# A change to a kernel

A Trainium2 kernel in raw Bass. Each change is traced through the code before it is run; then its result is given, and at the end why.

## The inputs

From the reference program:

~~~python
kernel_name = 'mk_recurrent_d1_jaxref_r8_2f67fb'
~~~

The reference program's inputs, by name, type and shape:

~~~text
L0_attn_x: float32 [4, 512, 128]
L0_attn_W_dkv: float32 [128, 32]
L0_attn_W_uk: float32 [32, 512]
L0_attn_W_uv: float32 [32, 512]
L0_attn_W_dq: float32 [128, 64]
L0_attn_W_uq: float32 [64, 512]
L0_attn_W_qr: float32 [64, 256]
L0_attn_W_kr: float32 [128, 32]
L0_attn_W_out: float32 [512, 128]
L0_attn_idx_wq: float32 [128, 256]
L0_attn_idx_wk: float32 [128, 64]
L0_attn_idx_w: float32 [4]
L0_attn_raw_delta: float32 [16]
L0_ffn_wqkv: float32 [2, 128, 1536]
L0_ffn_q_scale: float32 [2, 64]
L0_ffn_k_scale: float32 [2, 64]
L0_ffn_wo: float32 [2, 512, 128]
L0_ffn_ln_g: float32 [2, 128]
L0_ffn_ln_b: float32 [2, 128]
L0_ffn_w1: float32 [2, 128, 682]
L0_ffn_b1: float32 [2, 682]
L0_ffn_w2: float32 [2, 341, 128]
L0_ffn_b2: float32 [2, 128]
~~~

## The kernel

This version passes the check below. Parts that the changes do not touch are left out, as marked.

~~~python
from contextlib import ExitStack
import numpy as np
import concourse.bass as bass
from concourse import mybir
B, L, D = 4, 512, 128
P = 128
TILES = L // P
WIN = 64
NW_T = P // WIN
CKV, CQ, ROPE, HALF = 32, 64, 32, 16
HEADS, DH = 8, 64
IDX_HEADS = 4
TOPK = 96
FAR = TOPK - WIN
LAYERS = 2
INNER = HEADS * DH
HID = 341
HCH = [(0, 128), (128, 128), (256, HID - 256)]
PAIRS = HEADS // 2
SLOTS = 2 * WIN
SCALE = float((DH + ROPE) ** -0.5)
# ... lines 22 to 28 stand in the diff
    def add(self, name, width):
        self.at[name] = (self.n, self.n + width)
# ... lines 31 to 42 stand in the diff
        r.add(name, width)
    w = Columns()
    for name, width in (("dkv4", 128), ("dq", CQ), ("kr4", 128), ("kr4p", 128), ("idxq", IDX_HEADS * DH),
                        ("idxk2", 128), ("qr", 256), ("qrp", 256), ("qkv", LAYERS * 3 * INNER),
                        ("rot", LAYERS * 2 * INNER), ("wo", LAYERS * 4 * D), ("w1", LAYERS * 2 * HID),
                        ("w2", LAYERS * 3 * D), ("qks", LAYERS * 4), ("lng", LAYERS), ("lnb", LAYERS),
                        ("b1a", LAYERS * 3), ("b1g", LAYERS * 3), ("b2", LAYERS), ("idxw", IDX_HEADS),
# ... lines 50 to 52 left out
    for name, width in (("uqT", HEADS * CQ), ("ukT", HEADS * CKV), ("uvT", HEADS * CKV), ("out", HEADS * D)):
        s.add(name, width)
    return c, r, w, s
def constants():
    c, r, _, _ = layout()
    a = np.zeros((P, c.n), np.float32)
    def put(name, v):
# ... lines 60 to 66 stand in the diff
    half = np.arange(0, DH, 2, dtype=np.float32)
    inv = (1.0 / np.float32(10000.0) ** (half / np.float32(DH))).astype(np.float32)
    fr = (t[:, None] * inv[None, :]).astype(np.float32).astype(np.float64)
    fr = np.concatenate([fr, fr], 1)
    base = (half.astype(np.float64) + 0.4 * DH) / (1.4 * DH)
    power = (t.astype(np.float64) - L // 2) / float(WIN // 2)
# ... lines 73 to 75 left out
    for name, f in (("cos_q", np.cos(fr) * sc * 8.0), ("sin_q", np.sin(fr) * sc * 8.0 * sg),
                    ("cos_k", np.cos(fr) / sc), ("sin_k", np.sin(fr) / sc * sg)):
        put(name, np.tile(f.T, (2, 1)))
# ... lines 79 to 93 left out
    put("mask_a0", np.where(np.where(first, s >= WIN, al), 0.0, NEG))
    put("far_mask", np.where(p[None, :] <= p[:, None], 0.0, NEG))
    j = np.arange(FAR)[None, :]
    keep = j < (p[:, None] - (WIN - 1))
    put("keep0", keep)
    put("fill0", np.where(keep, 0, WIN + j))
# ... lines 100 to 107 stand in the diff
    rc = np.zeros((32, FAR, 32))
    rs = np.zeros((32, FAR, 32))
    for i in range(HALF):
        lo, hi = i, i + HALF
        rc[lo, :, lo] = rc[hi, :, hi] = np.cos(ang[:, i])
        rs[lo, :, lo] = rs[hi, :, hi] = -np.sin(ang[:, i])
# ... lines 114 to 118 left out
class Region:
    def __init__(self, full):
        self.full, self.jobs, self.read = full, {}, None
    def start(self, pe, job, read, count):
        assert job not in self.jobs, job
        self.jobs[job] = len(self.jobs) + 1
# ... lines 125 to 130 stand in the diff
    def __init__(self, sem):
        self.x_loaded = sem("x_loaded")
        self.dve_step = sem("dve_step")
# ... lines 134 to 136 left out
        self.xn_ready = sem("xn_ready")
        self.xnT_ready = sem("xnT_ready")
# ... lines 139 to 157 stand in the diff
        self.pT_ready = sem("pT_ready")
        self.o_ready = sem("o_ready")
# ... lines 160 to 163 left out
        self.rstdh_ready = sem("rstdh_ready")
        self.hn_ready = sem("hn_ready")
# ... lines 166 to 217 left out
def project(nc, b, k, scope):
    F, U32 = mybir.dt.float32, mybir.dt.uint32
    ALU, ACT, AX = mybir.AluOpType, mybir.ActivationFunctionType, mybir.AxisListType
# ... lines 221 to 253 stand in the diff
            mm = nc.tensor.matmul
            rZ.start(pe, "xnT", a.xnT_ready, 1)
            pe.wait_ge(a.xn_ready, TILES)
            for i in range(TILES):
# ... lines 258 to 291 stand in the diff
                    at = WIN + i * P - WIN * (1 - par)
                    last = mm(k.Z[:, par, :], hT[:, at:at + P], W("qkv", l * 3 * INNER + 2 * INNER, INNER),
                              start=True, stop=True)
                last.then_inc(rZ.full, 1)
# ... lines 296 to 315 stand in the diff
                pe.wait_ge(a.pT_ready, TILES * l + i + 1)
# ... lines 317 to 323 stand in the diff
                pe.wait_ge(a.hT_ready, 2 * l + 1)
                for n in range(8):
# ... lines 326 to 339 stand in the diff
                pe.wait_ge(a.o_ready, TILES * (l + 1))
                for c in range(PAIRS):
                    last = mm(k.Ub, W("wo", (l * PAIRS + c) * D, D), oT[:, c, :], start=(c == 0), stop=(c == PAIRS - 1))
                last.then_inc(rU.full, 1)
                rX.start(pe, f"mean{l}", a.hc_ready, l + 1)
                pe.wait_ge(a.hT_ready, 2 * l + 2)
                mm(k.X[:, 0, :], C("mean_ones"), hT[:, WIN:], start=True, stop=True).then_inc(rX.full, 1)
                rY.start(pe, f"var{l}", a.lnh_ready, l + 1)
                pe.wait_ge(a.sqh_ready, l + 1)
                mm(k.Y[:, 0, :], C("mean_ones"), sq[:, 0, :], start=True, stop=True).then_inc(rY.full, 1)
                pe.wait_ge(a.hng_ready, l + 1)
                for j, (off, n) in enumerate(HCH):
# ... lines 352 to 354 left out
                    mm(reg[0:n, 1, :], W("w1", l * 2 * HID + off, n), hng[:, :], start=True, stop=True).then_inc(r.full, 1)
# ... lines 356 to 359 left out
                last.then_inc(rU.full, 1)
        @block.sync
        def _(sp):
            sp.dma_start(k.x_in[:, :, :], k.x_d[bass.ds(b, 1), :, :].rearrange("a (i p) d -> p (a i) d", p=P)).then_inc(a.x_loaded, 16)
            sp.wait_ge(a.far_idx_ready, 1)
            for g in range(GR):
                sp.dma_start(k.scratch.rearrange("r (i g t) -> g r i t", g=GR, t=32)[g],
                             k.idx_h[32 * g:32 * g + 32, :, :]).then_inc(a.far_idx_stored, 16)
# ... lines 368 to 380 stand in the diff
        def _(act):
            op = nc.scalar.activation
            act.wait_ge(a.var_ready, 1)
            op(lnv[:, :], mv[:, :, 1], ACT.Ln, bias=C("eps")).then_inc(a.lnv_ready, 1)
            act.wait_ge(a.lnv_ready, 1)
# ... lines 386 to 418 stand in the diff
                    act.wait_ge(a.o_ready, TILES * l + i - 1)
# ... lines 420 to 449 stand in the diff
                    reg, r = pair(j)
                    act.wait_ge(r.full, r.nth(f"up{l}.{j}"))
                    if j >= 2:
                        act.wait_ge(a.hid_ready, 3 * l + j - 1)
                    op(gl[0:n, j % 2, :], reg[0:n, 0, :], ACT.Gelu, bias=W("b1g", 3 * l + j, 1, rows=n)).then_inc(a.gelu_ready, 1)
# ... lines 455 to 457 left out
        def _(dve):
            ve = nc.vector
            step = [0]
            def link(ins):
                step[0] += 1
# ... lines 463 to 469 stand in the diff
            for i in range(TILES):
                link(ve.bn_stats(stats[:, i, :], k.x_in[:, i, :]))
                ins = ve.bn_aggr(mv[:, i, :], stats[:, i, :])
            ins.then_inc(a.var_ready, 1)
            dve.wait_ge(a.rstd_ready, 1)
# ... lines 475 to 503 stand in the diff
                    link(ve.tensor_tensor(idx_f[:, :], idx_f[:, :], C("fill0"), ALU.add))
                link(ve.transpose(idx_t[:, :], idx_f[:, :]))
# ... lines 506 to 538 stand in the diff
            def copy_o(l, i):
# ... lines 540 to 563 stand in the diff
                dve.wait_ge(a.x1_ready, l + 1)
# ... lines 565 to 572 stand in the diff
                    dve.wait_ge(a.gelu_ready, 3 * l + j + 1)
                    ve.scalar_tensor_tensor(hid[0:n, j, :], reg[0:n, 1, :], W("b1a", 3 * l + j, 1, rows=n),
                                            gl[0:n, j % 2, :], ALU.add, ALU.mult).then_inc(a.hid_ready, 1)
                dve.wait_ge(rU.full, rU.nth(f"down{l}"))
                ve.scalar_tensor_tensor(x2[:, 1:], k.Ub, W("b2", l, 1), x1[:, 1:], ALU.add, ALU.add).then_inc(a.x2_ready, 1)
                dve.wait_ge(a.x2_ready, l + 1)
                x, off = x2, 1
def latents(nc, b, k, scope):
    F, BF = mybir.dt.float32, mybir.dt.bfloat16
    ALU, ACT = mybir.AluOpType, mybir.ActivationFunctionType
    a, C, W = k.sems, k.C, k.W
    def sb(name, shape, dt=F):
        return k.sb(name, shape, dt, scope)
# ... lines 586 to 592 left out
    rX, rY, rZ, rW = Region(a.x_full), Region(a.y_full), Region(a.z_full), Region(a.w_full)
    rU = Region(a.u_full)
    SOFT = ("kr", "qr0", "qr1")
    def tile(i):
        return slice(i * P, (i + 1) * P)
# ... lines 598 to 603 left out
    jobs = [(k.ckvS[:, :, 1, :], [k.CX[:, :, 32 * q:32 * q + 32] for q in range(3)], "r i d")]
# ... lines 605 to 614 left out
    with nc.Block() as block:
        @block.tensor
        def _(pe):
            mm = nc.tensor.matmul
            xnT = k.xnT[:, WIN:]
            rX.start(pe, "kr", a.soft_ready, 1)
            mm(k.X[:, 0, :], W("kr4"), xnT, start=True, stop=True)
            mm(k.X[:, 1, :], W("kr4p"), xnT, start=True, stop=True).then_inc(rX.full, 1)
            rZ.start(pe, "ckv", a.cq_ready, 1)
            mm(k.Z[0:CQ, 1, :], W("dq"), xnT, start=True, stop=True)
            mm(k.Z[:, 0, :], W("dkv4"), xnT, start=True, stop=True).then_inc(rZ.full, 1)
            rW.start(pe, "ckvs", a.ckvs_ready, 1)
            for i in range(TILES):
                for w in range(NW_T):
                    at = i * P + WIN * w
                    last = mm(k.Wb[:, (NW_T * i + w) * 32:(NW_T * i + w + 1) * 32], k.xnT[:, at:at + P],
                              W("dkv4", 0, CKV), start=True, stop=True)
            last.then_inc(rW.full, 1)
            pe.wait_ge(a.cq_ready, 1)
            for c in range(2):
# ... lines 635 to 637 left out
                mm(reg[:, 1, :], W("qrp", c * P, P, rows=CQ), cqT[:, :], start=True, stop=True).then_inc(r.full, 1)
            rU.start(pe, "qc0", a.qc_ready, 1)
            mm(k.Ub, k.m1[:, 0:P], cqT[:, :], start=True, stop=True).then_inc(rU.full, 1)
            rU.start(pe, "qc1", a.qc_ready, 2)
            mm(k.Ub, k.m1[:, P:2 * P], cqT[:, :], start=True, stop=True).then_inc(rU.full, 1)
# ... lines 643 to 651 left out
        def _(act):
            op = nc.scalar.activation
            def softplus_log(n):
                reg, r = soft_region(n)
                act.wait_ge(r.full, r.nth(SOFT[n]))
# ... lines 657 to 660 left out
                op(mag[:, :, :], mag[:, :, :], ACT.Exp, scale=-1.0).then_inc(a.expn_ready, 1)
                act.wait_ge(a.expn_ready, n + 1)
                op(mag[:, :, :], mag[:, :, :], ACT.Ln, bias=1.0).then_inc(a.log_ready, 1)
            def hi(s):
                if s == 0:
                    act.wait_ge(a.ckvs_ready, 1)
                elif s <= TILES:
                    reg, r = rank_region(s - 1)
                    act.wait_ge(r.full, r.nth(f"xr{s - 1}"))
# ... lines 670 to 673 left out
                op(jobs[s][1][0], jobs[s][0], ACT.Copy).then_inc(a.hi_ready, 1)
            def mid(s):
                act.wait_ge(a.rest_ready, s + 1)
                op(jobs[s][1][1], rest_of(s), ACT.Copy).then_inc(a.mid_ready, 1)
            softplus_log(0)
            act.wait_ge(rZ.full, rZ.nth("ckv"))
# ... lines 680 to 683 left out
            op(cqT[:, :], k.Z[0:CQ, 1, :], ACT.Copy).then_inc(a.cq_ready, 1)
            softplus_log(1)
            softplus_log(2)
            for c in range(2):
                act.wait_ge(rU.full, rU.nth(f"qc{c}"))
                op(k.qcT[:, c, :], k.Ub, ACT.Copy).then_inc(a.qc_ready, 1)
# ... lines 690 to 695 left out
        def _(pool):
            tt = nc.gpsimd.tensor_tensor
            for c in range(2):
                pool.wait_ge(a.soft_ready, c + 2)
                tt(pprod[:, 0, :], soft[:, c + 1, 0, :], C("tab_b_c"), ALU.mult).then_inc(a.pool_prod, 1)
                tt(pprod[:, 1, :], soft[:, c + 1, 1, :], C("tab_b_s"), ALU.mult).then_inc(a.pool_prod, 1)
                pool.wait_ge(a.pool_prod, 2 * c + 2)
                tt(k.qrB[:, c, :], pprod[:, 0, :], pprod[:, 1, :], ALU.add).then_inc(a.qb_ready, 1)
                pool.wait_ge(a.qb_ready, c + 1)
        @block.vector
        def _(dve):
            ve = nc.vector
            step = [0]
            def link(ins):
                step[0] += 1
                ins.then_inc(a.l_step, 1)
                dve.wait_ge(a.l_step, step[0])
            def softplus(n):
                reg, r = soft_region(n)
                dve.wait_ge(a.log_ready, n + 1)
                ve.scalar_tensor_tensor(soft[:, n, :, :], reg, 0.0, mag[:, :, :], ALU.max,
                                        ALU.add).then_inc(a.soft_ready, 1)
                dve.wait_ge(a.soft_ready, n + 1)
            def rotate(dst, n, done):
                link(ve.tensor_tensor(prod[:, 0, :], soft[:, n, 0, :], C("tab_a_c"), ALU.mult))
                link(ve.tensor_tensor(prod[:, 1, :], soft[:, n, 1, :], C("tab_a_s"), ALU.mult))
                ve.tensor_tensor(dst, prod[:, 0, :], prod[:, 1, :], ALU.add).then_inc(done, 1)
            def take_hi(s):
# ... lines 724 to 726 left out
                ve.tensor_tensor(rest_of(s), jobs[s][0], jobs[s][1][0], ALU.subtract).then_inc(a.rest_ready, 1)
            def lo(s):
                dve.wait_ge(a.mid_ready, s + 1)
                ve.tensor_tensor(jobs[s][1][2], rest_of(s), jobs[s][1][1], ALU.subtract).then_inc(a.lo_ready, 1)
# ... lines 731 to 738 left out
            dve.wait_ge(rW.full, rW.nth("ckvs"))
            ve.tensor_copy(k.ckvS[:, :, :, :], k.Wb[:, 0:TILES * NW_T * 32].rearrange("p (i w d) -> p i w d", w=NW_T, d=32)).then_inc(a.ckvs_ready, 1)
# ... lines 741 to 753 left out
        def _(sp):
            sp.wait_ge(a.lo_ready, len(jobs))
# ... lines 756 to 760 left out
def attend(nc, b, k, scope):
    F, BF, FH = mybir.dt.float32, mybir.dt.bfloat16, mybir.dt.float16
    ALU, ACT, AX = mybir.AluOpType, mybir.ActivationFunctionType, mybir.AxisListType
    a, C, W = k.sems, k.C, k.W
    def sb(name, shape, dt=F):
        return k.sb(name, shape, dt, scope)
# ... lines 767 to 777 left out
    nmax, bias = sb("jmax", [P, HEADS]), sb("jbias", [P, HEADS])
    rsum, rrec = sb("jsum", [P, HEADS]), sb("jrec", [P, HEADS])
# ... lines 780 to 783 left out
    rX, rY, rZ, rW = Region(a.x_full), Region(a.y_full), Region(a.z_full), Region(a.w_full)
    O2 = k.PS[:, 6:8, :]
    def tile(i):
        return slice(i * P, (i + 1) * P)
    def quad_region(o):
        return (k.Y, rY) if o % 2 == 0 else (k.Z, rZ)
    with nc.Block() as block:
        @block.tensor
        def _(pe):
            mm = nc.tensor.matmul
            def fetch(n):
# ... lines 795 to 801 left out
                last.then_inc(rZ.full, 1)
# ... lines 803 to 807 left out
                last.then_inc(rY.full, 1)
            def local_scores(i):
                rX.start(pe, f"ls{i}", a.lmasked, i + 1)
                for h in range(HEADS):
                    c, s0 = h // 4, (h % 4) * P
                    for w in range(NW_T):
                        t0 = i * P + w * WIN
# ... lines 815 to 835 left out
                    last = nc.tensor.transpose(k.X[:, h // 4, (h % 4) * P:(h % 4 + 1) * P], SC[:, i % 2, h, 0:SLOTS], C("ident"))
                last.then_inc(rX.full, 1)
            def weigh(i):
# ... lines 839 to 851 left out
                last.then_inc(rW.full, 1)
            def project_out(i):
# ... lines 854 to 862 left out
                nc.tensor.transpose(k.X[:, 1, 0:P], fT[:, :], C("ident")).then_inc(rX.full, 1)
# ... lines 864 to 905 left out
        def _(pool):
            for i in range(TILES):
                pool.wait_ge(a.jrecip_ready, i + 1)
                nc.gpsimd.tensor_tensor(SC[:, i % 2, :, :], SC[:, i % 2, :, :],
                                        rrec[:, :].unsqueeze(2).broadcast_to([P, HEADS, J]), ALU.mult).then_inc(a.jnormed, 1)
        @block.scalar
        def _(act):
            op = nc.scalar.activation
            def keep_content(n):
                q = n % QTR
                act.wait_ge(rZ.full, rZ.nth(f"gc{n}"))
# ... lines 917 to 920 left out
            for i in range(TILES):
# ... lines 922 to 929 left out
                for h in range(HEADS):
                    last = op(SC[:, i % 2, h, :], SC[:, i % 2, h, :], ACT.Exp, bias=bias[:, h:h + 1], scale=SCALE,
                              accum_out=rsum[:, h:h + 1])
# ... lines 933 to 945 left out
            def link(ins):
                step[0] += 1
                ins.then_inc(a.d_step, 1)
                dve.wait_ge(a.d_step, step[0])
# ... lines 950 to 1013 left out
def build(nc, x_d, const_d, rot_d, weights_d, setup_d, scratch, q_scratch, out_d):
    F, BF, FH, U32 = mybir.dt.float32, mybir.dt.bfloat16, mybir.dt.float16, mybir.dt.uint32
    ALU, ACT, AX = mybir.AluOpType, mybir.ActivationFunctionType, mybir.AxisListType
    cc, rr, ww, ss = layout()
    top = ExitStack()
    with top:
        def sb(name, shape, dt=F, ctx=top):
            return ctx.enter_context(nc.sbuf_tensor(name, shape, dt))
        def sem(name):
            return top.enter_context(nc.semaphore(name))
# ... lines 1024 to 1026 left out
        istack = sb("istack_bf", [96, 32], BF)
# ... lines 1028 to 1030 left out
        xnT = sb("xnT", [P, WIN + L])
        gate = sb("gate", [P, L])
        idx_h = sb("idx_h", [P, TILES, 32], FH)
        def C(name, rows=P):
            return consts[0:rows, cc.at[name][0]:cc.at[name][1]]
        def W(name, lo=0, width=None, r0=0, rows=P):
            s = ww.at[name][0] + lo
            return wts[r0:r0 + rows, s:(ww.at[name][1] if width is None else s + width)]
        PS = top.enter_context(nc.psum_tensor("PS", [P, 8, 512], F))
        X, Y, Z, Wb, Ub = PS[:, 0:2, :], PS[:, 2:4, :], PS[:, 4:6, :], PS[:, 6, :], PS[:, 7, :]
        loaded, setup_pe, setup_act, setup_dve = (sem(n) for n in ("loaded", "setup_pe", "setup_act", "setup_dve"))
        with ExitStack() as scope:
# ... lines 1043 to 1046 left out
            def S(name, lo, width):
                s = ss.at[name][0] + lo
                return setw[0:64, s:s + width]
            with nc.Block() as block:
# ... lines 1051 to 1066 left out
                def _(act):
# ... lines 1068 to 1070 left out
                    nc.scalar.activation(sig[:, 1:2], sig[:, 0:1], ACT.Sin, bias=C("negpi"),
                                         scale=float(2 * np.pi)).then_inc(setup_act, 1)
# ... lines 1073 to 1076 left out
                    def link(ins):
                        n[0] += 1
                        ins.then_inc(setup_dve, 1)
                        dve.wait_ge(setup_dve, n[0])
                    dve.wait_ge(loaded, 64)
                    link(nc.vector.memset(xnT[:, 0:WIN], 0.0))
                    link(nc.vector.tensor_copy(istack[:, :], C("istack", 96)))
# ... lines 1084 to 1103 left out
        k.sb, k.C, k.W, k.PS, k.X, k.Y, k.Z, k.Wb, k.Ub = sb, C, W, PS, X, Y, Z, Wb, Ub
        k.x_in, k.xnT, k.gate, k.idx_h, k.istack, k.m1, k.mo, k.rot_tab = x_in, xnT, gate, idx_h, istack, m1, mo, rot_tab
# ... lines 1106 to 1134 left out
def kernel(**inputs):
# ... lines 1136 to 1140 left out
    _, _, ww, ss = layout()
# ... lines 1142 to 1152 left out
    qks = np.stack([np.concatenate([s, s]) for l in range(LAYERS)
# ... lines 1154 to 1187 left out
~~~

## The check

Each version is built for the chip and then run in the instruction-level simulator with its race detector on. The run must end, and the outputs must be finite and agree with the reference within bounds. A version can fail by a data race, a semaphore race, a deadlock, NaN or inf, wrong values, a read of memory that it has not written, or a refusal by the build. The simulator fills memory that was never written with NaN and refuses most reads of bytes that still belong to an earlier tile.

## Change 1, to the kernel above

~~~diff
--- before.py
+++ after.py
@@ -22,7 +22,6 @@
 NEG = -1.0e30
 RB = 8
 GR = P // 32
-LN_SHIFT = 24
 class Columns:
     def __init__(self):
         self.at, self.n = {}, 0
@@ -31,12 +30,12 @@
         self.n += width
 def layout():
     c = Columns()
-    for name, width in (("ident", P), ("pair_ones", P), ("mean_ones", P), ("istack", 32),
+    for name, width in (("ident", P), ("pair_ones", 2), ("mean_ones", P), ("istack", 32),
                         ("cos_q", L), ("sin_q", L), ("cos_k", L), ("sin_k", L),
                         ("tab_a_c", L), ("tab_a_s", L), ("tab_b_c", L), ("tab_b_s", L),
                         ("mask_f0", P), ("mask_f", P), ("mask_a0", P), ("mask_a", P), ("far_mask", P),
                         ("keep0", FAR), ("fill0", FAR), ("iota", TILES), ("sgn", 1), ("eps", 1),
-                        ("tiny", 1), ("shift", 1), ("negpi", 1)):
+                        ("negpi", 1)):
         c.add(name, width)
     r = Columns()
     for name, width in (("rot_c", FAR * 32), ("rot_s", FAR * 32)):
@@ -60,7 +59,7 @@
         a[:, c.at[name][0]:c.at[name][1]] = v
     p = np.arange(P)
     put("ident", np.eye(P))
-    put("pair_ones", (p[:, None] // DH == p[None, :] // DH))
+    put("pair_ones", (p[:, None] // DH == np.arange(2)[None, :]))
     put("mean_ones", 1.0 / D)
     put("istack", (p[:, None] % 32 == np.arange(32)[None, :]) & (p[:, None] < 96))
     t = np.arange(L, dtype=np.float32)
@@ -100,8 +99,6 @@
     put("iota", p[:, None] + P * np.arange(TILES)[None, :])
     put("sgn", sgn[:, None])
     put("eps", 1e-5)
-    put("tiny", 2.0 ** -62)
-    put("shift", 0.5 * LN_SHIFT * np.log(2.0))
     put("negpi", -np.pi)
     rot = np.zeros((32, r.n), np.float32)
     ang = (WIN + np.arange(FAR))[:, None] * theta[None, :]
@@ -125,6 +122,8 @@
         if self.read:
             pe.wait_ge(*self.read)
         self.read = (read, count)
+    def more(self, job):
+        self.jobs[job] = len(self.jobs) + 1
     def nth(self, job):
         return self.jobs[job]
 class Signals:
@@ -139,19 +138,20 @@
         self.qi_ready = sem("qi_ready")
         self.ki_ready = sem("ki_ready")
         self.relu_ready = sem("relu_ready")
-        self.relu_used = sem("relu_used")
         self.far_idx_ready = sem("far_idx_ready")
         self.far_idx_stored = sem("far_idx_stored")
         self.hT_ready = sem("hT_ready")
         self.sq_ready = sem("sq_ready")
-        self.ln_ready = sem("ln_ready")
+        self.root_ready = sem("root_ready")
         self.rn_ready = sem("rn_ready")
+        self.zeroed = sem("zeroed")
         self.parts_ready = sem("parts_ready")
         self.ab_ready = sem("ab_ready")
-        self.qk_ready = sem("qk_ready")
+        self.k_ready = sem("k_ready")
         self.v_ready = sem("v_ready")
         self.masked_ready = sem("masked_ready")
         self.max_ready = sem("max_ready")
+        self.nbias_ready = sem("nbias_ready")
         self.prob_ready = sem("prob_ready")
         self.recip_ready = sem("recip_ready")
         self.prob_normed = sem("prob_normed")
@@ -221,33 +221,40 @@
     a, C, W = k.sems, k.C, k.W
     def sb(name, shape, dt=F):
         return k.sb(name, shape, dt, scope)
-    xn = sb("xn", [P, TILES, D])
+    def far_width(i):
+        return WIN + P * i
+    far_at = [sum(far_width(j) for j in range(i)) for i in range(TILES + 1)]
     stats, mv, lnv, rstd = sb("stats", [P, TILES, 6]), sb("mv", [P, TILES, 2]), sb("lnv", [P, TILES]), sb("rstd", [P, TILES])
-    qiT, kiT = sb("qiT", [P, 2, L]), sb("kiT", [P, L])
-    relu = sb("relu", [P, 2, 2, L])
-    score, best = sb("score", [P, L]), sb("best", [P, FAR])
+    qiT, kiZ = sb("qiT", [P, 2, L]), sb("kiZ", [P, 2, L])
+    relu = sb("relu", [P, 2, 2, far_at[TILES]])
+    score, best = sb("score", [P, 2, L]), sb("best", [P, FAR])
     idx_u, idx_f, idx_t = sb("idx_u", [P, FAR], U32), sb("idx_f", [P, FAR]), sb("idx_t", [P, FAR])
     hT = sb("hT", [P, WIN + L])
-    sq, lnr, rn = sb("sq", [P, 2, L]), sb("lnr", [P, L]), sb("rn", [P, 2, L])
-    pa, pb, ab = sb("pa", [P, 2, L]), sb("pb", [P, 2, L]), sb("ab", [P, 2, L])
-    qT, kT = sb("qT", [P, PAIRS, L]), sb("kT", [P, PAIRS, WIN + L])
+    sq, lnr, rn = sb("sq", [P, 2, L]), sb("lnr", [P, L]), sb("rn", [P, L])
+    root, rnorm = sb("root", [P, 2, PAIRS, TILES, 2]), sb("rnorm", [P, 2, PAIRS, TILES, 2])
+    pa, pb = sb("pa", [P, 2, L]), sb("pb", [P, 2, L])
+    ab, qT, kZ = sb("ab", [P, PAIRS, L]), sb("qT", [P, PAIRS, L]), sb("kZ", [P, PAIRS, 2, WIN + L])
     v = sb("v", [P, NW_T, TILES, INNER])
-    S = sb("S", [P, 2, HEADS, SLOTS])
-    nmax, rsum, rrec = sb("nmax", [P, 2, HEADS]), sb("rsum", [P, 2, HEADS]), sb("rrec", [P, 2, HEADS])
+    S = sb("S", [P, TILES, HEADS, SLOTS])
+    nmax, nbias = sb("nmax", [P, 2, HEADS]), sb("nbias", [P, 2, HEADS])
+    rsum, rrec = sb("rsum", [P, 2, HEADS]), sb("rrec", [P, 2, HEADS])
     pT, oT = sb("pT", [P, 2, HEADS, P]), sb("oT", [P, PAIRS, L])
     x1, x2 = sb("x1", [P, 1 + L]), sb("x2", [P, 1 + L])
-    hc, hn, hng = sb("hc", [P, L]), sb("hn", [P, L]), sb("hng", [P, L])
-    gl, hid = sb("gl", [P, 2, L]), sb("hid", [P, 3, L])
+    xn = pT[:, 0, 0:TILES, :]
+    spare = S[:, :, :, :].rearrange("p i h s -> p (i h s)").rearrange("p (n t) -> p n t", t=L)
+    hc, hn, hng, gl, hid = spare[:, 0, :], spare[:, 1, :], spare[:, 2, :], spare[:, 3:5, :], spare[:, 5:8, :]
     rX, rY, rZ = Region(a.x_full), Region(a.y_full), Region(a.z_full)
     rW, rU = Region(a.w_full), Region(a.u_full)
+    rk_wide = S[:, 0:2, :, :].rearrange("p a h s -> p (a h s)").rearrange("p (c i f) -> p c i f", c=PAIRS, i=TILES)
     def pair(n):
         return (k.X, rX) if n % 2 == 0 else (k.Y, rY)
-    def place(h):
-        return (h % 2) * PAIRS + h // 2
-    def far_width(i):
-        return WIN + P * i
+    def sums(n):
+        return (k.Ub, rU) if n < PAIRS else (k.Z[:, 0, :], rZ)
+    def half(par):
+        return slice(DH * par, DH * par + DH)
     def tile(i):
         return slice(i * P, (i + 1) * P)
+    K, Q = 0, 1
     with nc.Block() as block:
         @block.tensor
         def _(pe):
@@ -258,34 +265,48 @@
                 last = nc.tensor.transpose(k.Z[:, 0, tile(i)], xn[:, i, :], C("ident"))
             last.then_inc(rZ.full, 1)
             pe.wait_ge(a.xnT_ready, 1)
+            rY.start(pe, "ki", a.ki_ready, 1)
+            mm(k.Y[:, 0, :], W("idxk2"), k.xnT[:, WIN:], start=True, stop=True).then_inc(rY.full, 1)
             rX.start(pe, "qi", a.qi_ready, 1)
             for c in range(2):
                 last = mm(k.X[:, c, :], W("idxq", c * P, P), k.xnT[:, WIN:], start=True, stop=True)
             last.then_inc(rX.full, 1)
-            rY.start(pe, "ki", a.ki_ready, 1)
-            mm(k.Y[:, 0, :], W("idxk2"), k.xnT[:, WIN:], start=True, stop=True).then_inc(rY.full, 1)
+            pe.wait_ge(a.zeroed, 1)
+            pe.wait_ge(a.ki_ready, 1)
             pe.wait_ge(a.qi_ready, 1)
-            pe.wait_ge(a.ki_ready, 1)
             for i in range(TILES):
                 for hp in range(2):
                     reg, r = pair(hp)
                     r.start(pe, f"idx{i}.{hp}", a.relu_ready, 2 * i + hp + 1)
                     for j in range(2):
-                        last = mm(reg[:, j, 0:far_width(i)], qiT[64 * j:64 * j + 64, hp, tile(i)],
-                                  kiT[64 * j:64 * j + 64, 0:far_width(i)], start=True, stop=True)
+                        last = mm(reg[:, j, 0:far_width(i)], qiT[:, hp, tile(i)], kiZ[:, j, 0:far_width(i)],
+                                  start=True, stop=True)
                     last.then_inc(r.full, 1)
             def qk(l, n):
-                c, which = n // 2, n % 2
+                c, which = n % PAIRS, 1 - n // PAIRS
                 reg, r = pair(n)
                 r.start(pe, f"qk{l}.{n}", a.parts_ready, 8 * l + n + 1)
                 mm(reg[:, 0, :], W("qkv", l * 3 * INNER + which * INNER + c * P, P), hT[:, WIN:], start=True, stop=True)
                 mm(reg[:, 1, :], W("rot", l * 2 * INNER + which * INNER + c * P, P), hT[:, WIN:],
                    start=True, stop=True).then_inc(r.full, 1)
             def square_sums(l, n):
-                reg, r = (k.Wb, rW) if n % 2 == 0 else (k.Ub, rU)
-                r.start(pe, f"ss{l}.{n}", a.ln_ready, 8 * l + n + 1)
+                reg, r = sums(n)
+                if n % PAIRS == 0:
+                    r.start(pe, f"ss{l}.{n}", a.root_ready, 2 * l + 1 + n // PAIRS)
+                else:
+                    r.more(f"ss{l}.{n}")
                 pe.wait_ge(a.sq_ready, 8 * l + n + 1)
-                mm(reg, C("pair_ones"), sq[:, n % 2, :], start=True, stop=True).then_inc(r.full, 1)
+                for i in range(TILES):
+                    at = (n % PAIRS * TILES + i) * 2
+                    last = mm(reg[:, at:at + 2], sq[:, n % 2, tile(i)], C("pair_ones"), start=True, stop=True)
+                last.then_inc(r.full, 1)
+            def spread_k(l, c):
+                rW.start(pe, f"rk{l}.{c}", a.k_ready, PAIRS * l + c + 1)
+                pe.wait_ge(a.rn_ready, 2 * l + 1)
+                for i in range(TILES):
+                    last = mm(k.Wb[:, tile(i)], rk_wide[:, c, i, :], C("ident"),
+                              start=True, stop=True)
+                last.then_inc(rW.full, 1)
             def values(l, i):
                 rZ.start(pe, f"v{l}.{i}", a.v_ready, TILES * l + i + 1)
                 for par in range(2):
@@ -296,20 +317,17 @@
             def scores(l, i):
                 reg, r = pair(i)
                 r.start(pe, f"s{l}.{i}", a.masked_ready, TILES * l + i + 1)
-                pe.wait_ge(a.qk_ready, 8 * l + 8)
                 for h in range(HEADS):
-                    r0, c = 64 * (h % 2), h // 2
                     for w in range(NW_T):
                         t0 = i * P + w * WIN
-                        last = mm(reg[64 * w:64 * w + 64, h % 2, c * P:(c + 1) * P],
-                                  qT[r0:r0 + 64, c, t0:t0 + WIN], kT[r0:r0 + 64, c, t0:t0 + SLOTS],
-                                  start=True, stop=True)
+                        last = mm(reg[64 * w:64 * w + 64, h // 4, (h % 4) * P:(h % 4 + 1) * P],
+                                  qT[:, h // 2, t0:t0 + WIN], kZ[:, h // 2, h % 2, t0:t0 + SLOTS], start=True, stop=True)
                 last.then_inc(r.full, 1)
             def prob_T(l, i):
                 rZ.start(pe, f"t{l}.{i}", a.pT_ready, TILES * l + i + 1)
                 pe.wait_ge(a.prob_normed, TILES * l + i + 1)
-                for u in range(HEADS):
-                    last = nc.tensor.transpose(k.Z[:, u // 4, (u % 4) * P:(u % 4 + 1) * P], S[:, i % 2, u, :], C("ident"))
+                for h in range(HEADS):
+                    last = nc.tensor.transpose(k.Z[:, h // 4, (h % 4) * P:(h % 4 + 1) * P], S[:, i, h, :], C("ident"))
                 last.then_inc(rZ.full, 1)
             def weigh_values(l, i):
                 rW.start(pe, f"o{l}.{i}", a.o_ready, TILES * l + i + 1)
@@ -317,7 +335,7 @@
                 for h in range(HEADS):
                     for w in range(NW_T):
                         last = mm(k.Wb[64 * (h % 2):64 * (h % 2) + 64, (h // 2) * P + w * WIN:(h // 2) * P + (w + 1) * WIN],
-                                  v[:, w, i, h * DH:(h + 1) * DH], pT[:, i % 2, place(h), w * WIN:(w + 1) * WIN],
+                                  v[:, w, i, h * DH:(h + 1) * DH], pT[:, i % 2, h, w * WIN:(w + 1) * WIN],
                                   start=True, stop=True)
                 last.then_inc(rW.full, 1)
             for l in range(LAYERS):
@@ -326,14 +344,23 @@
                     qk(l, n)
                     if n:
                         square_sums(l, n - 1)
-                    if n % 2:
-                        values(l, n // 2)
+                    if n > PAIRS:
+                        spread_k(l, n - PAIRS - 1)
                 square_sums(l, 7)
-                pe.wait_ge(a.v_ready, TILES * (l + 1))
+                spread_k(l, PAIRS - 1)
+                values(l, 0)
+                pe.wait_ge(a.ab_ready, 8 * l + 8)
+                pe.wait_ge(a.k_ready, PAIRS * (l + 1))
                 scores(l, 0)
-                for i in range(TILES):
-                    if i + 1 < TILES:
-                        scores(l, i + 1)
+                scores(l, 1)
+                values(l, 1)
+                scores(l, 2)
+                values(l, 2)
+                scores(l, 3)
+                prob_T(l, 0)
+                values(l, 3)
+                weigh_values(l, 0)
+                for i in range(1, TILES):
                     prob_T(l, i)
                     weigh_values(l, i)
                 rU.start(pe, f"wo{l}", a.x1_ready, l + 1)
@@ -368,13 +395,20 @@
             sp.wait_ge(a.far_idx_stored, 16 * GR)
         @block.gpsimd
         def _(pool):
+            for par in range(2):
+                nc.gpsimd.memset(kiZ[half(1 - par), par, :], 0.0)
+            for par in range(2):
+                nc.gpsimd.memset(kZ[half(1 - par), :, par, :], 0.0)
+                last = nc.gpsimd.memset(kZ[half(par), :, par, 0:WIN], 0.0)
+            last.then_inc(a.zeroed, 1)
             for l in range(LAYERS):
                 for n in range(8):
                     pool.wait_ge(a.parts_ready, 8 * l + n + 1)
-                    nc.gpsimd.tensor_tensor(ab[:, n % 2, :], pa[:, n % 2, :], pb[:, n % 2, :], ALU.add).then_inc(a.ab_ready, 1)
+                    dst = ab[:, n, :] if n < PAIRS else qT[:, n - PAIRS, :]
+                    nc.gpsimd.tensor_tensor(dst, pa[:, n % 2, :], pb[:, n % 2, :], ALU.add).then_inc(a.ab_ready, 1)
                 for i in range(TILES):
                     pool.wait_ge(a.recip_ready, TILES * l + i + 1)
-                    nc.gpsimd.tensor_tensor(S[:, i % 2, :, :], S[:, i % 2, :, :],
+                    nc.gpsimd.tensor_tensor(S[:, i, :, :], S[:, i, :, :],
                                             rrec[:, i % 2, :].unsqueeze(2).broadcast_to([P, HEADS, SLOTS]),
                                             ALU.mult).then_inc(a.prob_normed, 1)
         @block.scalar
@@ -386,33 +420,46 @@
             op(rstd[:, :], lnv[:, :], ACT.Exp, scale=-0.5).then_inc(a.rstd_ready, 1)
             act.wait_ge(rZ.full, rZ.nth("xnT"))
             op(k.xnT[:, WIN:], k.Z[:, 0, :], ACT.Copy).then_inc(a.xnT_ready, 1)
+            act.wait_ge(rY.full, rY.nth("ki"))
+            act.wait_ge(a.zeroed, 1)
+            for par in range(2):
+                last = op(kiZ[half(par), par, :], k.Y[half(par), 0, :], ACT.Copy)
+            last.then_inc(a.ki_ready, 1)
             act.wait_ge(rX.full, rX.nth("qi"))
             op(qiT[:, :, :], k.X, ACT.Copy).then_inc(a.qi_ready, 1)
-            act.wait_ge(rY.full, rY.nth("ki"))
-            op(kiT[:, :], k.Y[:, 0, :], ACT.Copy).then_inc(a.ki_ready, 1)
             for i in range(TILES):
                 for hp in range(2):
                     reg, r = pair(hp)
                     act.wait_ge(r.full, r.nth(f"idx{i}.{hp}"))
-                    if i:
-                        act.wait_ge(a.relu_used, 2 * (i - 1) + hp + 1)
-                    op(relu[:, hp, :, 0:far_width(i)], reg[:, :, 0:far_width(i)], ACT.Relu).then_inc(a.relu_ready, 1)
-            def norm(l, n):
-                reg, r = (k.Wb, rW) if n % 2 == 0 else (k.Ub, rU)
-                act.wait_ge(r.full, r.nth(f"ss{l}.{n}"))
-                if 8 * l + n:
-                    act.wait_ge(a.rn_ready, 8 * l + n)
-                op(lnr[:, :], reg, ACT.Ln, bias=C("tiny"), scale=float(2 ** LN_SHIFT)).then_inc(a.ln_ready, 1)
-                act.wait_ge(a.ln_ready, 8 * l + n + 1)
-                if 8 * l + n >= 2:
-                    act.wait_ge(a.qk_ready, 8 * l + n - 1)
-                op(rn[:, n % 2, :], lnr[:, :], ACT.Exp, bias=C("shift"), scale=-0.5).then_inc(a.rn_ready, 1)
+                    op(relu[:, hp, :, far_at[i]:far_at[i + 1]], reg[:, :, 0:far_width(i)], ACT.Relu).then_inc(a.relu_ready, 1)
+            def squares(l, n):
+                reg, r = pair(n)
+                act.wait_ge(r.full, r.nth(f"qk{l}.{n}"))
+                if n >= 2:
+                    r = sums(n - 2)[1]
+                    act.wait_ge(r.full, r.nth(f"ss{l}.{n - 2}"))
+                elif l:
+                    act.wait_ge(rZ.full, rZ.nth(f"ss{l - 1}.{6 + n}"))
+                    act.wait_ge(rY.full, rY.nth(f"var{l - 1}"))
+                op(sq[:, n % 2, :], reg[:, 0, :], ACT.Square).then_inc(a.sq_ready, 1)
+            def norms(l, which):
+                reg, r = sums(PAIRS * which)
+                act.wait_ge(r.full, r.nth(f"ss{l}.{PAIRS * which + PAIRS - 1}"))
+                if l:
+                    act.wait_ge(a.rn_ready, 2 * (l - 1) + which + 1)
+                op(root[:, which, :, :, :].rearrange("p c i e -> p (c i e)"), reg[:, 0:PAIRS * TILES * 2],
+                   ACT.Sqrt).then_inc(a.root_ready, 1)
             def exps(l, i):
-                act.wait_ge(a.max_ready, TILES * l + i + 1)
+                act.wait_ge(a.nbias_ready, TILES * l + i + 1)
+                if i >= 2:
+                    act.wait_ge(a.recip_ready, TILES * l + i - 1)
                 for h in range(HEADS):
-                    last = op(S[:, i % 2, h, :], S[:, i % 2, h, :], ACT.Exp, bias=nmax[:, i % 2, h:h + 1],
-                              accum_out=rsum[:, i % 2, h:h + 1])
+                    last = op(S[:, i, h, :], S[:, i, h, :], ACT.Exp, bias=nbias[:, i % 2, h:h + 1],
+                              scale=rnorm[:, Q, h // 2, i, h % 2:h % 2 + 1], accum_out=rsum[:, i % 2, h:h + 1])
                 last.then_inc(a.prob_ready, 1)
+            def copy_v(l, i):
+                act.wait_ge(rZ.full, rZ.nth(f"v{l}.{i}"))
+                op(v[:, :, i, :], k.Z, ACT.Copy).then_inc(a.v_ready, 1)
             def copy_pT(l, i):
                 act.wait_ge(rZ.full, rZ.nth(f"t{l}.{i}"))
                 if i >= 2:
@@ -420,30 +467,27 @@
                 op(pT[:, i % 2, :, :], k.Z.rearrange("p a (h t) -> p (a h) t", h=4), ACT.Copy).then_inc(a.pT_ready, 1)
             for l in range(LAYERS):
                 for n in range(8):
-                    reg, r = pair(n)
-                    act.wait_ge(r.full, r.nth(f"qk{l}.{n}"))
-                    op(sq[:, n % 2, :], reg[:, 0, :], ACT.Square).then_inc(a.sq_ready, 1)
-                    if n:
-                        norm(l, n - 1)
-                    if n % 2:
-                        i = n // 2
-                        act.wait_ge(rZ.full, rZ.nth(f"v{l}.{i}"))
-                        op(v[:, :, i, :], k.Z, ACT.Copy).then_inc(a.v_ready, 1)
-                norm(l, 7)
+                    squares(l, n)
+                    if n == PAIRS:
+                        norms(l, K)
+                norms(l, Q)
+                copy_v(l, 0)
                 exps(l, 0)
+                copy_v(l, 1)
                 exps(l, 1)
+                copy_v(l, 2)
+                exps(l, 2)
                 copy_pT(l, 0)
-                exps(l, 2)
-                copy_pT(l, 1)
+                copy_v(l, 3)
                 exps(l, 3)
-                copy_pT(l, 2)
-                copy_pT(l, 3)
+                for i in range(1, TILES):
+                    copy_pT(l, i)
                 act.wait_ge(a.hc_ready, l + 1)
                 op(sq[:, 0, :], hc[:, :], ACT.Square).then_inc(a.sqh_ready, 1)
                 act.wait_ge(rY.full, rY.nth(f"var{l}"))
                 op(lnr[:, :], k.Y[:, 0, :], ACT.Ln, bias=C("eps")).then_inc(a.lnh_ready, 1)
                 act.wait_ge(a.lnh_ready, l + 1)
-                op(rn[:, 0, :], lnr[:, :], ACT.Exp, scale=-0.5).then_inc(a.rstdh_ready, 1)
+                op(rn[:, :], lnr[:, :], ACT.Exp, scale=-0.5).then_inc(a.rstdh_ready, 1)
                 act.wait_ge(a.hn_ready, l + 1)
                 op(hng[:, :], hn[:, :], ACT.Identity, bias=W("lnb", l, 1), scale=W("lng", l, 1)).then_inc(a.hng_ready, 1)
                 for j, (off, n) in enumerate(HCH):
@@ -463,7 +507,6 @@
                 ins.then_inc(a.dve_step, 1)
                 dve.wait_ge(a.dve_step, step[0])
             link(ve.memset(hT[:, 0:WIN], 0.0))
-            link(ve.memset(kT[:, :, 0:WIN], 0.0))
             link(ve.memset(x1[:, 0:1], 0.0))
             link(ve.memset(x2[:, 0:1], 0.0))
             dve.wait_ge(a.x_loaded, 16)
@@ -475,29 +518,23 @@
             for i in range(TILES):
                 ve.tensor_scalar(xn[:, i, :], k.x_in[:, i, :], mv[:, i, 0:1], rstd[:, i:i + 1], ALU.subtract,
                                  ALU.mult).then_inc(a.xn_ready, 1)
-            for i in range(TILES):
-                n = far_width(i)
-                for hp in range(2):
-                    dve.wait_ge(a.relu_ready, 2 * i + hp + 1)
-                    for j in range(2):
-                        h = 2 * hp + j
-                        if h == 0:
-                            link(ve.tensor_scalar(score[:, 0:n], relu[:, 0, 0, 0:n], W("idxw", 0, 1), None, ALU.mult))
-                        elif j == 0:
-                            link(ve.scalar_tensor_tensor(score[:, 0:n], relu[:, hp, j, 0:n], W("idxw", h, 1),
-                                                         score[:, 0:n], ALU.mult, ALU.add))
-                        else:
-                            ve.scalar_tensor_tensor(score[:, 0:n], relu[:, hp, j, 0:n], W("idxw", h, 1),
-                                                    score[:, 0:n], ALU.mult, ALU.add).then_inc(a.relu_used, 1)
-                            dve.wait_ge(a.relu_used, 2 * i + hp + 1)
+            def sum_heads(i):
+                n, at = far_width(i), slice(far_at[i], far_at[i + 1])
+                out = score[:, i % 2, 0:n]
+                dve.wait_ge(a.relu_ready, 2 * i + 2)
+                link(ve.tensor_scalar(out, relu[:, 0, 0, at], W("idxw", 0, 1), None, ALU.mult))
+                for h in range(1, IDX_HEADS):
+                    link(ve.scalar_tensor_tensor(out, relu[:, h // 2, h % 2, at], W("idxw", h, 1), out, ALU.mult, ALU.add))
                 c0 = max(n - P, 0)
-                link(ve.tensor_tensor(score[:, c0:n], score[:, c0:n], C("far_mask")[:, P - (n - c0):], ALU.add))
-                for q in range(FAR // 8):
-                    e = slice(8 * q, 8 * q + 8)
-                    link(ve.max(best[:, e], score[:, 0:n]))
-                    link(ve.max_index(idx_u[:, e], best[:, e], score[:, 0:n]))
-                    if q < FAR // 8 - 1:
-                        link(ve.match_replace(score[:, 0:n], best[:, e], score[:, 0:n], -3.0e38))
+                link(ve.tensor_tensor(score[:, i % 2, c0:n], score[:, i % 2, c0:n], C("far_mask")[:, P - (n - c0):], ALU.add))
+            def next_best(i, q):
+                n, e = far_width(i), slice(8 * q, 8 * q + 8)
+                out = score[:, i % 2, 0:n]
+                link(ve.max(best[:, e], out))
+                link(ve.max_index(idx_u[:, e], best[:, e], out))
+                if q < FAR // 8 - 1:
+                    link(ve.match_replace(out, best[:, e], out, -3.0e38))
+            def keep_indices(i):
                 link(ve.tensor_copy(idx_f[:, :], idx_u[:, :]))
                 if i == 0:
                     link(ve.tensor_tensor(idx_f[:, :], idx_f[:, :], C("keep0"), ALU.mult))
@@ -506,33 +543,53 @@
                 ins = ve.tensor_copy(k.idx_h[:, i, :], idx_t[:, :])
                 if i < TILES - 1:
                     link(ins)
-            ins.then_inc(a.far_idx_ready, 1)
+                else:
+                    ins.then_inc(a.far_idx_ready, 1)
             def shift_tokens(src, off):
                 link(ve.tensor_copy(hT[0:64, WIN:], src[0:64, off:off + L]))
                 ve.tensor_copy(hT[64:128, WIN:], src[64:128, off - 1:off - 1 + L]).then_inc(a.hT_ready, 1)
             def parts(l, n):
                 reg, r = pair(n)
-                cos, sin = (("cos_q", "sin_q"), ("cos_k", "sin_k"))[n % 2]
+                which = n // PAIRS
+                cos, sin = (("cos_k", "sin_k"), ("cos_q", "sin_q"))[which]
                 dve.wait_ge(r.full, r.nth(f"qk{l}.{n}"))
-                link(ve.scalar_tensor_tensor(pb[:, n % 2, :], reg[:, 1, :], W("qks", 4 * l + 2 * (n % 2) + 1, 1), C(sin),
+                if 8 * l + n >= 2:
+                    dve.wait_ge(a.ab_ready, 8 * l + n - 1)
+                link(ve.scalar_tensor_tensor(pb[:, n % 2, :], reg[:, 1, :], W("qks", 4 * l + 2 * (1 - which) + 1, 1), C(sin),
                                              ALU.mult, ALU.mult))
                 dve.wait_ge(a.sq_ready, 8 * l + n + 1)
-                ve.scalar_tensor_tensor(pa[:, n % 2, :], reg[:, 0, :], W("qks", 4 * l + 2 * (n % 2), 1), C(cos),
+                ve.scalar_tensor_tensor(pa[:, n % 2, :], reg[:, 0, :], W("qks", 4 * l + 2 * (1 - which), 1), C(cos),
                                         ALU.mult, ALU.mult).then_inc(a.parts_ready, 1)
-            def normed(l, n):
-                dve.wait_ge(a.ab_ready, 8 * l + n + 1)
-                dve.wait_ge(a.rn_ready, 8 * l + n + 1)
-                dst = qT[:, n // 2, :] if n % 2 == 0 else kT[:, n // 2, WIN:]
-                ve.scalar_tensor_tensor(dst, rn[:, n % 2, :], 1.0e12, ab[:, n % 2, :], ALU.min,
-                                        ALU.mult).then_inc(a.qk_ready, 1)
+            def inverse_norms(l, which):
+                dve.wait_ge(a.root_ready, 2 * l + which + 1)
+                r = rnorm[:, which, :, :, :]
+                link(ve.tensor_scalar(r, root[:, which, :, :, :], 1.0e-12, None, ALU.max))
+                if which == Q:
+                    ve.reciprocal(r, r).then_inc(a.rn_ready, 1)
+                else:
+                    link(ve.reciprocal(r, r))
+                    ve.tensor_copy(rk_wide.rearrange("p c i (e f) -> p (c i e) f", e=2),
+                                   r.rearrange("p c i e -> p (c i e)").unsqueeze(2).broadcast_to([P, PAIRS * TILES * 2, DH])
+                                   ).then_inc(a.rn_ready, 1)
+            def norm_k(l, c):
+                dve.wait_ge(a.ab_ready, 8 * l + c + 1)
+                dve.wait_ge(rW.full, rW.nth(f"rk{l}.{c}"))
+                link(ve.tensor_tensor(kZ[half(0), c, 0, WIN:], ab[half(0), c, :], k.Wb[half(0), :], ALU.mult))
+                ve.tensor_tensor(kZ[half(1), c, 1, WIN:], ab[half(1), c, :], k.Wb[half(1), :], ALU.mult).then_inc(a.k_ready, 1)
             def mask_max(l, i):
                 reg, r = pair(i)
                 dve.wait_ge(r.full, r.nth(f"s{l}.{i}"))
-                ve.tensor_tensor(S[:, i % 2, :, :], reg.rearrange("p a (h s) -> p (a h) s", h=4),
+                ve.tensor_tensor(S[:, i, :, :], reg.rearrange("p a (h s) -> p (a h) s", h=4),
                                  C("mask_f0" if i == 0 else "mask_f").unsqueeze(1).broadcast_to([P, HEADS, SLOTS]),
                                  ALU.add).then_inc(a.masked_ready, 1)
                 dve.wait_ge(a.masked_ready, TILES * l + i + 1)
-                ve.tensor_reduce(nmax[:, i % 2, :], S[:, i % 2, :, :], AX.X, ALU.max, negate=True).then_inc(a.max_ready, 1)
+                ve.tensor_reduce(nmax[:, i % 2, :], S[:, i, :, :], AX.X, ALU.max, negate=True).then_inc(a.max_ready, 1)
+                dve.wait_ge(a.max_ready, TILES * l + i + 1)
+                if i >= 2:
+                    dve.wait_ge(a.prob_ready, TILES * l + i - 1)
+                ve.tensor_tensor(nbias[:, i % 2, :].rearrange("p (c e) -> p c e", e=2),
+                                 nmax[:, i % 2, :].rearrange("p (c e) -> p c e", e=2), rnorm[:, Q, :, i, :],
+                                 ALU.mult).then_inc(a.nbias_ready, 1)
             def recips(l, i):
                 dve.wait_ge(a.prob_ready, TILES * l + i + 1)
                 ve.reciprocal(rrec[:, i % 2, :], rsum[:, i % 2, :]).then_inc(a.recip_ready, 1)
@@ -540,24 +597,40 @@
                 dve.wait_ge(rW.full, rW.nth(f"o{l}.{i}"))
                 ve.tensor_copy(oT[:, :, tile(i)], k.Wb.rearrange("p (c t) -> p c t", c=PAIRS)).then_inc(a.o_ready, 1)
             x, off = k.xnT, WIN
+            dve.wait_ge(a.xnT_ready, 1)
             for l in range(LAYERS):
                 shift_tokens(x, off)
                 for n in range(8):
                     parts(l, n)
-                    if n:
-                        normed(l, n - 1)
-                normed(l, 7)
+                    if n == 1:
+                        sum_heads(2 * l)
+                    if n == PAIRS:
+                        inverse_norms(l, K)
+                    if n > PAIRS:
+                        norm_k(l, n - PAIRS - 1)
+                norm_k(l, PAIRS - 1)
+                inverse_norms(l, Q)
+                dve.wait_ge(a.rn_ready, 2 * l + 2)
                 mask_max(l, 0)
+                next_best(2 * l, 0)
+                mask_max(l, 1)
                 recips(l, 0)
-                mask_max(l, 1)
+                next_best(2 * l, 1)
+                mask_max(l, 2)
                 recips(l, 1)
+                next_best(2 * l, 2)
+                mask_max(l, 3)
+                recips(l, 2)
+                next_best(2 * l, 3)
+                recips(l, 3)
+                keep_indices(2 * l)
+                sum_heads(2 * l + 1)
                 copy_o(l, 0)
-                mask_max(l, 2)
-                recips(l, 2)
+                next_best(2 * l + 1, 0)
                 copy_o(l, 1)
-                mask_max(l, 3)
-                recips(l, 3)
+                next_best(2 * l + 1, 1)
                 copy_o(l, 2)
+                next_best(2 * l + 1, 2)
                 copy_o(l, 3)
                 dve.wait_ge(rU.full, rU.nth(f"wo{l}"))
                 ve.tensor_tensor(x1[:, 1:], k.Ub, x[:, off:off + L], ALU.add).then_inc(a.x1_ready, 1)
@@ -565,8 +638,10 @@
                 shift_tokens(x1, 1)
                 dve.wait_ge(rX.full, rX.nth(f"mean{l}"))
                 ve.tensor_tensor(hc[:, :], hT[:, WIN:], k.X[:, 0, :], ALU.subtract).then_inc(a.hc_ready, 1)
+                next_best(2 * l + 1, 3)
+                keep_indices(2 * l + 1)
                 dve.wait_ge(a.rstdh_ready, l + 1)
-                ve.tensor_tensor(hn[:, :], hc[:, :], rn[:, 0, :], ALU.mult).then_inc(a.hn_ready, 1)
+                ve.tensor_tensor(hn[:, :], hc[:, :], rn[:, :], ALU.mult).then_inc(a.hn_ready, 1)
                 for j, (o, n) in enumerate(HCH):
                     reg, r = pair(j)
                     dve.wait_ge(r.full, r.nth(f"up{l}.{j}"))
~~~

### Trace

1. The hunks in diff order.
- Constants: `LN_SHIFT`, `tiny` and `shift` go; `pair_ones` shrinks to 2 columns.
- `Region.more` adds a job with no wait.
- Semaphores: `relu_used`, `ln_ready`, `qk_ready` go; `root_ready`, `zeroed`, `k_ready`, `nbias_ready` come.
- Buffers: `kiZ`, `kZ`, wide `relu`, two-slot `score`, four-slot `S`, `nbias`, `root`, `rnorm`; `xn` lies in `pT`; `hc`, `hn`, `hng`, `gl`, `hid`, `rk_wide` lie in `S`.
- PE: full-K index matmuls, K pairs before Q pairs, `square_sums` into bank 7 or 4, `spread_k` into bank 6, new order of values, scores and `prob_T`.
- Pool: memsets; sums into `ab` or `qT`; `S[:, i]` scaled by `rrec[:, i % 2]`.
- ACT: `squares`, `norms` with Sqrt, `exps` with a per-partition scale, `copy_v`.
- DVE: selection work split up, `inverse_norms`, `norm_k`, `nbias`, new order of `mask_max`, `recips`, `copy_o`.

2. Space. Growth in bytes per partition: relu +8192, S +8192, kZ +9216, kiZ +2048, score +2048, ab +4096, small tiles +576; xn -2048, rn -2048, the five aliased buffers -16384, constants -512. Net is about +13.4 KB. The `project` scope is 136872 bytes. The top-level allocations are partly left out, so the total cannot be formed.

3. Index part. `far_at` = 0, 64, 256, 576, 1024, and `relu` holds 1024 columns per head, so each tile has its own columns and removing `relu_used` leaves no reuse. `kiZ[:, j]` is zero on the other half, so full-K `qiT[:, hp]` gives head 2hp+j. PE waits `zeroed` and `ki_ready` first. `sum_heads(i)` waits `relu_ready` 2i+2. `best` and `idx_u` serve one tile until `keep_indices`. Closed.

4. Norms. `mm(reg[:, at:at + 2], sq[..., tile(i)], C("pair_ones"))` yields [tokens, 2] at column (c·4+i)·2+e, matching `root` in order (c i e). Only disjoint columns are written, with no accumulation, so clearing the bank's written-bits by each start does no harm. `more` adds one job per increment, so ss0..ss3 count consecutively in bank 7 and ss4..ss7 in bank 4. `rk_wide` has 2·8·128 = 2048 columns = 4·4·128; the matmul with `ident` puts the factor for token t on partitions e·64..e·64+63. `norm_k` reads one PSUM and one SBUF operand with equal start partitions. `root` is guarded in layer 1 by `rn_ready` 1 and 2. Closed.

5. Does PE deadlock in the projection loop? At n=5 `spread_k(l,0)` waits `rn_ready` 2l+1, which needs `root_ready` from ACT after squares(4), which needs ss2, and ss3; both are issued by n=4. At n=6 `spread_k(1)` waits `k_ready` 1, given by `norm_k(0)` after parts(5), whose qk5 is already issued. `parts` waits `ab_ready` 8l+n-1, exactly the Pool sum of n-2. No cycle.

6. Aliases. `mask_max(l,0)` overwrites `rk_wide`; `norm_k(3)` has waited rk3, so PE has read it. `hc` is written after DVE saw `wo`, so every prob_T is done. In layer 1 `rk_wide` overlays `hc`, `hn`, `hng`, `gl`; DVE waited `down0`, which follows their readers. `xn` in `pT` is read before `xnT` fills, and ACT waits for that long before `copy_pT`. Closed.

7. Attention arithmetic. `kZ[:, c, e, t0:t0+128]` selects head 2c+e. Score rows are query tokens, so `scale=rnorm[:, Q, h // 2, i, h % 2:...]` is per partition, and `nbias` = -max·rnorm agrees with it. Head placement h//4, h%4 is the same in scores, `mask_max`, `prob_T`, `copy_pT` and `weigh_values`. The values match the old formula.

8. Attention order, layer 0. PE: values0, s0, s1, values1, s2, values2, s3, prob_T0, values3, weigh0, then tiles 1 to 3. ACT: copy_v0, exps0, copy_v1, exps1, copy_v2, exps2, copy_pT0, copy_v3, exps3. values1 waits `v_ready` 1, s2 waits `masked_ready` 1, prob_T0 waits `v_ready` 3 and `prob_normed` 1, values3 waits `pT_ready` 1. Each is supplied by work already reachable. prob_T1 waits `v_ready` 4, which replaces the removed `pe.wait_ge(a.v_ready, ...)`. No cycle.

9. Two-slot buffers here. `rsum`: `exps(2)` waits `recip_ready` 1, so the reciprocal has read slot 0. `nbias`: `mask_max(2)` waits `prob_ready` 1. `pT`: `o_ready` guards it. `rrec` remains: who protects slot 0 from `recips(l, 2)`?

10. Writer and reader of `rrec[:, 0]` are
`ve.reciprocal(rrec[:, i % 2, :], rsum[:, i % 2, :]).then_inc(a.recip_ready, 1)` on DVE, and the Pool multiply of `S[:, i, :, :]` by `rrec[:, i % 2, :]`, which ends in `then_inc(a.prob_normed, 1)`. The Pool read for tile 0 starts after `recip_ready` 1. The DVE write for tile 2 follows only `dve.wait_ge(a.prob_ready, 3)` and earlier DVE work.

11. Does a chain from `prob_normed` 1 reach that write? The only printed waiter is PE in `prob_T`, issued after scores(3). `prob_ready` 3 comes from exps2, which needs `nbias_ready` 3, `recip_ready` 1, and copy_v2 before it; copy_v2 needs values2, ahead of prob_T0. ACT reaches copy_pT0 only after exps2. DVE's `mask_max(3)` before `recips(2)` needs s3, also ahead of prob_T0. `next_best` waits only on DVE's own `dve_step`. No chain exists.

12. Before the change, DVE ran `copy_o(0)` ahead of `recips(2)`: `o` tile 0 required pT, hence prob_T0, hence `prob_normed` 1. Now `recips(2)` and `recips(3)` both precede `copy_o(0)`. For slot 1, `prob_ready` 4 implies copy_pT0 and so `prob_normed` 1, but not `prob_normed` 2, which only prob_T1 awaits. The tile 1 Pool read against `recips(3)` is unordered as well. The four-deep `S` removed the S hazard but left `rrec` two deep.

13. Is the engine pair ordered in hardware? The Trainium skill's architecture overview says engines run in parallel and synchronise only through semaphores. The Pool and DVE shared-port lock is contention, not an ordering. Pool will usually have finished the multiply by then, so values may well come out right, but a detector judging by waits sees an unordered read and write of `rrec`.

14. Ranking: the `rrec` reuse is missing its order on every schedule, first in layer 0 at tile 2, then tile 3 and again in layer 1. Space is undecidable from the printed lines. No deadlock or value fault was found. The forecast is a data race on `rrec` between the GpSimd multiply and the VectorE reciprocal.

Verdict before the run: it fails with a data race (chance of passing: 15 in 100).

### Result

The version failed with a data race.

~~~text
RaceCondition: Single-core race (core 0)
WRITE(rrec) without proper synchronization with prior op READ(rrec) which is Pool instruction #20, but this WRITE is only synchronized with Pool instructions through #19.
Prior Instruction I-869 :  PL TensorTensor wait:S[recip_ready]>=1 out=[dt.float32@S_set:[[4096, 128], [1, 1024]]] in=[dt.float32@S_set:[[4096, 128], [1, 1024]], dt.float32@rrec_set:[[16, 128], [1, 8], [0, 128]]] op=AluOpType.mult  update:S[prob_normed]++1
Current Instruction I-1299 : DVE Reciprocal wait:S[prob_ready]>=3 out=[dt.float32@rrec_set:[[16, 128], [1, 8]]] in=[dt.float32@rsum_set:[[16, 128], [1, 8]]]  update:S[recip_ready]++1
~~~

## Why change 1 failed

Another version passed the same check. Against the failing version (the hunks that bear on the fault; one other is left out):

~~~diff
--- before.py
+++ after.py
@@ -236,8 +236,8 @@
     ab, qT, kZ = sb("ab", [P, PAIRS, L]), sb("qT", [P, PAIRS, L]), sb("kZ", [P, PAIRS, 2, WIN + L])
     v = sb("v", [P, NW_T, TILES, INNER])
     S = sb("S", [P, TILES, HEADS, SLOTS])
-    nmax, nbias = sb("nmax", [P, 2, HEADS]), sb("nbias", [P, 2, HEADS])
-    rsum, rrec = sb("rsum", [P, 2, HEADS]), sb("rrec", [P, 2, HEADS])
+    nmax, nbias = sb("nmax", [P, TILES, HEADS]), sb("nbias", [P, TILES, HEADS])
+    rsum, rrec = sb("rsum", [P, TILES, HEADS]), sb("rrec", [P, TILES, HEADS])
     pT, oT = sb("pT", [P, 2, HEADS, P]), sb("oT", [P, PAIRS, L])
     x1, x2 = sb("x1", [P, 1 + L]), sb("x2", [P, 1 + L])
     xn = pT[:, 0, 0:TILES, :]
@@ -409,7 +409,7 @@
                 for i in range(TILES):
                     pool.wait_ge(a.recip_ready, TILES * l + i + 1)
                     nc.gpsimd.tensor_tensor(S[:, i, :, :], S[:, i, :, :],
-                                            rrec[:, i % 2, :].unsqueeze(2).broadcast_to([P, HEADS, SLOTS]),
+                                            rrec[:, i, :].unsqueeze(2).broadcast_to([P, HEADS, SLOTS]),
                                             ALU.mult).then_inc(a.prob_normed, 1)
         @block.scalar
         def _(act):
@@ -583,16 +581,14 @@
                                  C("mask_f0" if i == 0 else "mask_f").unsqueeze(1).broadcast_to([P, HEADS, SLOTS]),
                                  ALU.add).then_inc(a.masked_ready, 1)
                 dve.wait_ge(a.masked_ready, TILES * l + i + 1)
-                ve.tensor_reduce(nmax[:, i % 2, :], S[:, i, :, :], AX.X, ALU.max, negate=True).then_inc(a.max_ready, 1)
+                ve.tensor_reduce(nmax[:, i, :], S[:, i, :, :], AX.X, ALU.max, negate=True).then_inc(a.max_ready, 1)
                 dve.wait_ge(a.max_ready, TILES * l + i + 1)
-                if i >= 2:
-                    dve.wait_ge(a.prob_ready, TILES * l + i - 1)
-                ve.tensor_tensor(nbias[:, i % 2, :].rearrange("p (c e) -> p c e", e=2),
-                                 nmax[:, i % 2, :].rearrange("p (c e) -> p c e", e=2), rnorm[:, Q, :, i, :],
+                ve.tensor_tensor(nbias[:, i, :].rearrange("p (c e) -> p c e", e=2),
+                                 nmax[:, i, :].rearrange("p (c e) -> p c e", e=2), rnorm[:, Q, :, i, :],
                                  ALU.mult).then_inc(a.nbias_ready, 1)
             def recips(l, i):
                 dve.wait_ge(a.prob_ready, TILES * l + i + 1)
-                ve.reciprocal(rrec[:, i % 2, :], rsum[:, i % 2, :]).then_inc(a.recip_ready, 1)
+                ve.reciprocal(rrec[:, i, :], rsum[:, i, :]).then_inc(a.recip_ready, 1)
             def copy_o(l, i):
                 dve.wait_ge(rW.full, rW.nth(f"o{l}.{i}"))
                 ve.tensor_copy(oT[:, :, tile(i)], k.Wb.rearrange("p (c t) -> p c t", c=PAIRS)).then_inc(a.o_ready, 1)
~~~

`rrec` has two slots. In layer 0 the Pool multiply for tile 0 (I-869, `wait:S[recip_ready]>=1`) reads slot 0 and signals `prob_normed`. The reciprocal for tile 2 (I-1299, `wait:S[prob_ready]>=3`) rewrites slot 0. Only PE's `prob_T` waits on `prob_normed`, and `prob_T(l, 0)` is now issued after `scores(l, 3)`. DVE reaches `recips(l, 2)` through `mask_max(l, 3)` and the third `exps`, neither of which needs `prob_T(l, 0)`. DVE is therefore ordered only through Pool #19, while the read is #20.

The passing kernel ran `copy_o(l, 0)` before `recips(l, 2)`. That copy needs `o` of tile 0, hence `prob_T`, hence `prob_normed` 1. The change moved `recips(l, 2)` and `recips(l, 3)` ahead of it, so that all four `recips` now precede it.

The repair makes `rrec` `[P, TILES, HEADS]` and indexes it by `i` in the Pool multiply and in `ve.reciprocal`. Reuse then comes a layer later, behind `prob_T`, `weigh_values` and the `wo` wait, so it cures the race. The four-deep `nmax`, `nbias` and `rsum` are not needed for this fault; with them the printed hunks drop the `prob_ready` wait in `mask_max`.

The deciding rule, from the architecture overview of the Trainium skill, is that engines synchronise only through semaphores; the message applies it. A chip has no order here either, so a late Pool read could take tile 2's reciprocals. Whether the timing ever allows it is not run.

The trace in hindsight. Steps 9 to 12 decided it: step 9 singled out `rrec` as the unprotected two-slot buffer, step 10 named the pair that the message prints, step 11 found no chain from `prob_normed`, and step 12 found the protection lost with the old place of `copy_o`. Steps 2, 3, 4, 5, 8 and 12 recount correctly, including 136872 bytes. The total space, left open in step 2 because top-level lines are left out, is settled by the passing version, which is only slightly larger. That pass also supports the no-cycle findings of steps 5 and 8. The tile 1 read against `recips(3)`, named in step 12, is a second instance that the message does not name; the passing version lacks it.

To carry over. When a reordering moves a write of a two-slot buffer ahead of another engine's work, trace the reader's completion semaphore to that write; deepening one buffer (`S`) does not protect a companion (`rrec`) read by the same instruction.
